# A change to a kernel

A Trainium2 kernel in raw Bass. Each change is traced through the code before it is run; then its result is given, and at the end why.

## The kernel

This version passes the check below. Parts that the changes do not touch are left out, as marked.

~~~python
from contextlib import ExitStack, contextmanager
import itertools
import numpy as np
import concourse.bass as bass
from concourse import mybir
def build_program(nc, t, out):
    f32, i32 = mybir.dt.float32, mybir.dt.int32
    ALU, ACT, AX = mybir.AluOpType, mybir.ActivationFunctionType, mybir.AxisListType
    ds = bass.ds
    P = 128
    N, D = t["x"].shape
    E, ED = t["edge_attr_16"].shape
    LAYERS = t["L1_gnn_W1"].shape[0]
    HEADS, DK = t["L0_gnn_rel_att"].shape[:2]
    J = 4
    CHUNK = J * P
    CHUNKS = -(-E // CHUNK)
    EP = CHUNKS * CHUNK
    WINDOWS = -(-N // P)
# ... lines 20 to 22 left out
    STEPS = CHUNKS + WINDOWS - 1
    LAST = STEPS
    assert STEPS % 2 == 0 and CHUNKS % 4 == 0 and WINDOWS % 2 == 1
    RING = 7
# ... lines 27 to 29 left out
    FH = J * HEADS
    AGGW = D + HEADS + 1
    COLS = D + HEADS + 1
    EPS = 1e-5
    FLOOR = -1.5e38
    CHUNK_, SLOT_, WIN_, GROUP_, END_ = (0, 255), (8, 7), (11, 63), (17, 7), (20, 1)
    UNROLL = 4
    BEFORE = 1
# ... lines 38 to 41 left out
    HALVES = ((0, 4), (4, 7))
    assert HALVES[-1][1] == GROUP
    N_ONEHOT = LAST + 2
    N_STEP = LAST + 1
    N_AGG = LAST + 1
    ctx = ExitStack()
    with ctx:
        def sb(name, shape, dt=f32):
            return ctx.enter_context(nc.sbuf_tensor(name, shape, dt))
        def pb(name, shape, dt=f32):
            return ctx.enter_context(nc.psum_tensor(name, shape, dt))
        def sem(name):
            return ctx.enter_context(nc.semaphore(name))
# ... lines 55 to 58 left out
        dst_d = dram("dst_padded", (EP,))
# ... lines 60 to 63 left out
        score_d = dram("scores_by_edge", (EP * HEADS,))
        weight_d = dram("weights_by_edge", (EP * HEADS,))
# ... lines 66 to 68 left out
        away_d = dram("distances_by_step", (2 * P, CHUNK))
# ... lines 70 to 72 left out
        sums = sb("sums", [P, max(WINDOWS * AGGW, kv_words)])
        agg = sums[:, 0:WINDOWS * AGGW].rearrange("p (w k) -> p w k", k=AGGW)
        kv_rows = sums[:, 0:kv_words].rearrange("p (s j d) -> p s j d", s=RING, j=J)
        score = sb("score", [P, CHUNKS, FH])
        q_res = sb("q_res", [P, WINDOWS + 1, D])
# ... lines 78 to 101 stand in the diff
        gate = sb("gate", [P, 2, J, D])
# ... lines 103 to 116 left out
        away_rows = nodes[:, 0:2 * CHUNK].rearrange("p (g e) -> p g e", g=2)
# ... lines 118 to 130 stand in the diff
        cmp = agg_words[:, 3 * FLAT:3 * FLAT + CHUNKS]
        dst_words = rows[:, :]
# ... lines 133 to 144 left out
        edge_nb = sb("edge_nb", [P, 2])
# ... lines 146 to 156 stand in the diff
        cnt = sb("cnt", [P, 3, 2])
# ... lines 158 to 164 left out
        word = sb("word", [P, 5, 2], i32)
        chunk_of = sb("chunk_of", [P, 2], i32)
        base_of = sb("base_of", [P, 2])
# ... lines 168 to 199 left out
        ends = sb("ends", [P, 4, HEADS])
# ... lines 201 to 204 left out
        ps_seg = [pb("ps_seg0", [P, 512]), pb("ps_seg1", [P, 512])]
        ps_big = [pb("ps_big0", [P, 512]), pb("ps_big1", [P, 512])]
        seg_banks = lambda k: ps_seg + ps_big if isinstance(k, int) and k == 1 else ps_seg
        ps_t = [pb("ps_t0", [P, 512]), pb("ps_t1", [P, 512])]
        ps_mm = [pb("ps_mm0", [P, 512]), pb("ps_mm1", [P, 512])]
        numbers = ps_mm[0][:, 0:P]
        nothing = ps_seg[0][:, 0:1]
        dst_loaded = sem("dst_loaded")
# ... lines 213 to 219 stand in the diff
        table_made = sem("table_made")
# ... lines 221 to 224 left out
        words_loaded = sem("words_loaded")
        away_fetched = sem("away_fetched")
        away_made = sem("away_made")
        away_stored = sem("away_stored")
        away_loaded = sem("away_loaded")
# ... lines 230 to 249 left out
        table_cleared = sem("table_cleared")
# ... lines 251 to 268 left out
        values_landed = [sem(f"values_landed{r}") for r in range(RING)]
        spilled = [sem(f"spilled{r}") for r in range(RING)]
# ... lines 271 to 274 left out
        onehot_ready = sem("onehot_ready")
        q_spread = sem("q_spread")
        products_made = sem("products_made")
        partial_made = sem("partial_made")
        score_added = sem("score_added")
        weighted = sem("weighted")
        ones_set = sem("ones_set")
        segsum_ready = sem("segsum_ready")
        agg_added = sem("agg_added")
# ... lines 284 to 286 left out
        agg_cleared = sem("agg_cleared")
# ... lines 288 to 294 stand in the diff
        deviation_used = sem("deviation_used")
# ... lines 296 to 305 left out
        scores_stored = sem("scores_stored")
        scores_flat = sem("scores_flat")
# ... lines 308 to 310 left out
        carry_row = sem("carry_row")
# ... lines 312 to 319 stand in the diff
        waits_alone = {e: sem(f"waits_alone_{e}") for e in ("pe", "act", "dve", "pool", "sp")}
# ... lines 321 to 326 left out
        sum_no = lambda k: k - 1
        WORD_LOADS = 11
        N_ODD = LAST // 2 + 1
        onehot_no = lambda k, s: k * N_ONEHOT + s + (1 if isinstance(k, int) and k == 0 else N_ODD - N_ONEHOT + 1)
        GROUPS = WINDOWS // GROUP
        def wait_alone(eng, name, semaphore, value):
            eng.wait_ge(semaphore, value).then_inc(waits_alone[name], 1)
# ... lines 334 to 349 left out
            def get(self, field, most, step=0):
                shift, mask = field
                value = (self.rows[self.at + step] >> shift) & mask
                return nc.s_assert_within(value, 0, most, skip_runtime_bounds_check_because="the table holds no more")
            def ends(self, step):
                return (self.rows[self.at + step] >> END_[0]) != 0
        def each_step(eng, name, body, after=None, buffers=2, behind=None, turns=(0, LAST // UNROLL)):
# ... lines 357 to 385 left out
        def each_turn(eng, name, table, columns, body, turns=(0, LAST // UNROLL)):
            def make_turn(i):
                regs = [eng.alloc_register(f"{name}_word{n}_{next(load_no)}") for n in range(columns.stop - columns.start)]
                eng.load(regs, table[0:1, ds(i, 1), columns].rearrange("a i n -> a (i n)"))
                body(i, [eng.snap(r, donate=True) for r in regs])
                for r in regs:
                    eng.free_register(r)
            begin, end = turns
            if end - begin == 1:
                make_turn(begin)
            else:
                with engine_loop(eng, begin, end) as i:
                    make_turn(i)
        @contextmanager
        def clamped(eng, words, least, most):
            regs = [eng.alloc_register(f"clamped{n}_{next(load_no)}") for n in range(len(words))]
            for r, value in zip(regs, words):
                eng.reg_alu(r, value, least, ALU.max)
            yield [up_to(eng.snap(r, donate=True), most) for r in regs]
            for r in regs:
                eng.free_register(r)
        def up_to(value, most):
            return nc.s_assert_within(value, 0, most, skip_runtime_bounds_check_because="the table holds no more")
# ... lines 409 to 423 left out
        def each_chunk(eng, slots, body):
            for r in range(slots):
                body(r, r, 0)
            with engine_loop(eng, 1, CHUNKS // slots - 1) as g:
                for r in range(slots):
                    body(g * slots + r, r, g)
            for r in range(slots):
                body(CHUNKS - slots + r, r, CHUNKS // slots - 1)
        def is_first(s):
            return isinstance(s, int) and s == 0
# ... lines 434 to 468 left out
        def _(sp):
# ... lines 470 to 493 left out
            with if_unsorted(sp, "sp"):
# ... lines 495 to 507 left out
# ... lines 508 to 515 stand in the diff
            sp.dma_start(steps[0:1, :], steps_d.rearrange("(a s) -> a s", a=1)).then_inc(steps_loaded, 16)
            sp.wait_ge(words_made, 1)
            sp.dma_start(words_d.rearrange("f (g p) -> p f g", p=P), word[:, :, :]).then_inc(words_stored, 16)
            sp.dma_start(tab_d[1].rearrange("(p w) d -> p (w d)", p=P),
                         score[:, :, :].rearrange("p c k -> p (c k)")[:, 0:WINDOWS * D]).then_inc(table_cleared, 16)
# ... lines 521 to 530 left out
            def store_scores(turn):
                sp.dma_start(by_chunk(score_d)[:, ds(turn * RING, RING), :], score[:, ds(turn * RING, RING), :])\
                    .then_inc(scores_stored, 16)
# ... lines 534 to 541 left out
            def chunk_pass(k, kind, read_sem, read_base, table=0, also=None):
# ... lines 543 to 574 left out
                wait_alone(sp, "sp", read_sem, read_base)
# ... lines 576 to 587 left out
                def make_turn(turn, half, more=True):
                    early = 0 if isinstance(turn, int) and turn == 1 else 1
                    freed, regs = load_free(turn * RING - (RING + early), RING + early)
                    for r in range(RING):
                        if kind == "scores":
                            wait_alone(sp, "sp", read_sem, freed[early + r])
                            sp.wait_ge(spilled[r], turn * 16).then_inc(slot_free, 1)
                        elif gathers:
                            sp.wait_ge(read_sem, freed[early + r] + read_base).then_inc(slot_free, 1)
# ... lines 597 to 602 stand in the diff
                                wait_alone(sp, "sp", score_added, freed[0])
# ... lines 604 to 614 left out
                if kind == "scores":
# ... lines 616 to 638 stand in the diff
                for to, source in (
                    (sum_words[0:1, :, 0:4], by_turn(SUM_, BEFORE, 4)),
                    (sum_words[0:1, :, 4:5], by_turn(ENDS_, 0, 1)),
                    (sum_words[0:1, :, 5:6], by_turn(ENDED_, 0, 1)),
                    (sum_words[0:1, :, 6:7], by_turn(ENDS_, UNROLL, 1)),
                    (sum_words[0:1, :, 7:8], by_turn(ENDED_, UNROLL, 1)),
                    (row_words[0:1, :, 0:4], by_turn(SLOTS_, BEFORE + 1, 4)),
                    (row_words[0:1, :, 4:5], by_turn(SLOTS_, BEFORE + 1 + UNROLL, 1)),
                    (row_words[0:1, :, 5:9], by_turn(COUNT_, BEFORE + 1, 4)),
                    (row_words[0:1, :, 9:10], by_turn(COUNT_, BEFORE + 1 + UNROLL, 1)),
                    (row_words[0:1, :, 10:11], by_turn(ENDS_, 0, 1)),
# ... lines 650 to 662 stand in the diff
# ... lines 663 to 675 left out
        def _(pool):
# ... lines 677 to 681 left out
# ... lines 682 to 689 stand in the diff
            nc.gpsimd.iota(step_id[:, :], [[P, 2]], base=0, channel_multiplier=1,
                           allow_small_or_imprecise_dtypes=True)
# ... lines 692 to 753 left out
# ... lines 754 to 763 stand in the diff
                    out=vals[:, r, :, 0:D].rearrange("p j (h d) -> p j h d", d=DK),
                    in0=vals[:, r, :, 0:D].rearrange("p j (h d) -> p j h d", d=DK),
# ... lines 766 to 774 stand in the diff
# ... lines 775 to 778 left out
        def _(pe):
            pe.sem_inc(node_turned, 1)
# ... lines 781 to 851 left out
# ... lines 852 to 868 stand in the diff
                for (a, b), source, bank in halves:
# ... lines 870 to 885 left out
            def attend_turn(g):
                turn_group(0, g, halves_u)
# ... lines 888 to 909 stand in the diff
# ... lines 910 to 917 left out
                def layer_sum(g):
                    sum_products(n, g, halves_u, lambda i: [(of_window(group_h, i), w2[:, :])],
# ... lines 920 to 928 stand in the diff
                                                start=n == 0, stop=n == 1)
                    last.then_inc(gates_added, 1)
# ... lines 931 to 940 left out
                add_gates(0, 0, mark_base)
# ... lines 942 to 948 stand in the diff
                    told = [pe.compute_val(i * UNROLL + add_base + (n + 1)) for n in range(1, UNROLL + 1)]
                    marked = [pe.compute_val(i * UNROLL + mark_base + n) for n in range(1, UNROLL + 1)]
# ... lines 951 to 953 left out
                    for n in range(1, UNROLL + 1):
# ... lines 955 to 961 stand in the diff
                        part = {1: layer_turn, 2: layer_hidden, 3: layer_sum}.get(n)
# ... lines 963 to 969 left out
            for i_conv in range(3):
# ... lines 971 to 982 left out
# ... lines 983 to 989 stand in the diff
                sum_rows(0, 0, onehot_no(k, 0))
                def conv_steps(i, words):
                    marked = [pe.compute_val(i * UNROLL + onehot_no(k, n)) for n in range(1, UNROLL + 1)]
# ... lines 993 to 1002 stand in the diff
                            with pe.If(words[10] != 0), clamped(pe, words[11:12], 0, GROUPS - 1) as group:
# ... lines 1004 to 1008 left out
        def _(act):
# ... lines 1010 to 1095 left out
            copies_u = [(group_t, ps_t[n], h) for n, h in enumerate(HALVES)]
            copies_self = [(self_t, ps_big[n], h) for n, h in enumerate(HALVES)]
            def copy_group(n, g, copies):
# ... lines 1099 to 1120 stand in the diff
                    last = nc.scalar.activation(h_res[:, ds(g * GROUP + i, 1), :].rearrange("p w d -> p (w d)"),
                                                x_res[:, ds(g * GROUP + i, 1), :].rearrange("p w d -> p (w d)"), ACT.Relu,
                                                bias=group_nmr[:, i:i + 1], scale=group_rstd[:, i:i + 1])
                last.then_inc(group_done, 1)
                wait_alone(act, "act", group_done, g + 1)
                act.sem_inc(deviation_used, 1)
                store_group(0, g, 0)
            def attend_group(g):
# ... lines 1129 to 1143 stand in the diff
                        act.wait_ge(node_mm1_ready, (l * GROUPS + g) * 2 + (h + 1))
                        nc.scalar.activation(group_h[:, a * P:b * P], ps_t[h][:, 0:(b - a) * P], ACT.Silu,
                                             bias=b1_col[:, 0:1]).then_inc(node_h_ready, 1)
# ... lines 1147 to 1184 left out
        def _(dve):
# ... lines 1186 to 1278 left out
            for v, group in ((1, end_f), (2, group_f)):
# ... lines 1280 to 1286 stand in the diff
            V.tensor_scalar(base_of[:, :], wf[:, 0, :], float(P), None, ALU.mult)
            V.tensor_copy(word[:, ENDED_, :], group_f).then_inc(words_made, 1)
# ... lines 1289 to 1310 left out
            def keep_qkv(w, b, turn):
# ... lines 1312 to 1317 left out
                V.tensor_tensor(kv_out[:, b, :], ps_big[u][:, D:3 * D],
# ... lines 1319 to 1326 stand in the diff
                                       dst_rows[:, ds(slot, 1), :].rearrange("p s (e j) -> p (s e) j", j=J),
                                       node_id[:, ds(w, 1)],
                                       nothing.rearrange("p (e j) -> p e j", j=1).to_broadcast([P, P, J]),
                                       ALU.subtract, ALU.is_equal).then_inc(onehot_ready, 1)
# ... lines 1331 to 1370 left out
            def add_skip(first, end):
                for g in range(first, end):
                    seven = slice(g * GROUP, (g + 1) * GROUP)
                    chain(V.scalar_tensor_tensor(group_y[:, :, :], h_res[:, seven, :], alpha[:, 1:2],
# ... lines 1375 to 1380 stand in the diff
            add_skip(0, EARLY)
            dve.wait_ge(scores_flat, 16)
# ... lines 1383 to 1406 left out
            for h in range(HEADS):
                chain(V.scalar_tensor_tensor(b_e[:, :, h], from_left, carry[:, 0, h:h + 1], b_e[:, :, h], ALU.add, ALU.max))
                chain(V.scalar_tensor_tensor(b_e[:, :, h], from_right, carry[:, 1, h:h + 1], b_e[:, :, h], ALU.add, ALU.max))
# ... lines 1410 to 1426 stand in the diff
                                       away[:, ds(at, J)].rearrange("p (j a) -> p j a", a=1).to_broadcast([P, J, P]),
                                       ALU.add, ALU.is_equal).then_inc(onehot_ready, 1)
            def sum_pass(k, start, finish, halves=2):
# ... lines 1430 to 1435 stand in the diff
                def end_group(g):
# ... lines 1437 to 1447 stand in the diff
                        V.tensor_tensor(mine, mine, ps_seg[(n - 1) % 2][:, 0:D], ALU.add).then_inc(agg_added, 1)
                        mark_step(at, (n + 1) % 2)
                    with dve.If(words[4] != 0), clamped(dve, words[5:6], 0, GROUPS - 1) as group:
                        end_group(group[0])
# ... lines 1452 to 1462 stand in the diff
            def summed(h, banks=ps_t):
                first, end = HALVES[h]
                return banks[h][:, 0:(end - first) * D].rearrange("p (w d) -> p w d", d=D)
            def win(a, w, width=D):
                return a[:, ds(w, 1), 0:width].rearrange("p w d -> p (w d)")
# ... lines 1468 to 1488 left out
            OPS_NORM = OPS_STATISTICS + 1
# ... lines 1490 to 1496 stand in the diff
                                grp(agg, g).rearrange("p w (h d) -> p w h d", d=DK),
                                rden[:, :, :].rearrange("p w (h a) -> p w h a", a=1).to_broadcast([P, GROUP, HEADS, DK]),
                                ALU.mult).then_inc(node_in_ready, 1)
            def add_attention(g):
                wait_alone(dve, "dve", node_mm2_ready, g * 2 + 2)
                do = Chain(dve, group_chain[0], g * OPS_ATT)
                for h in range(2):
                    last = V.scalar_tensor_tensor(of_half(x_res, g, h), summed(h, ps_t), alpha[:, 0:1], of_half(x_res, g, h),
                                                  ALU.mult, ALU.add)
                do(last, alone=True)
                dve.sem_inc(node_finished, 1)
                for i in range(GROUP):
                    last = V.bn_stats(group_stats[:, i, :], win(x_res, g * GROUP + i))
                do(last, alone=True)
            def finish_attention(g):
                do = Chain(dve, group_chain[0], g * OPS_ATT + 2)
                for i in range(GROUP):
                    last = V.bn_aggr(group_mv[:, i, :], group_stats[:, i, :])
                do(last, alone=True)
                inverse_root(do, group_root[:, 2, :], group_mv[:, :, 1], EPS, group_root[:, 0, :], group_root[:, 1, :])
                wait_alone(dve, "dve", deviation_used, g + 1)
                V.tensor_copy(group_rstd[:, :], group_root[:, 2, :])
# ... lines 1519 to 1552 stand in the diff
                k = l + L1_PASS
                def start_layer(g):
                    do = Chain(dve, group_chain[1], (l * GROUPS + g) * OPS_LAYER)
                    V.tensor_tensor(group_u, grp(h_res, g), grp(agg, g), ALU.add).then_inc(node_in_ready, 1)
# ... lines 1557 to 1636 left out
~~~

## The check

Each version is built for the chip and then run in the instruction-level simulator with its race detector on. The run must end, and the outputs must be finite and agree with the reference within bounds. A version can fail by a data race, a semaphore race, a deadlock, NaN or inf, wrong values, a read of memory that it has not written, or a refusal by the build. The simulator fills memory that was never written with NaN and refuses most reads of bytes that still belong to an earlier tile.

## Change 1, to the kernel above

~~~diff
--- before.py
+++ after.py
@@ -78,24 +78,24 @@
         scan_a = q_res[:, :, :].rearrange("p w d -> p (w d)")[:, 0:FLAT * HEADS]
         scan_b = sums[:, 0:FLAT * HEADS]
         rows = sb("rows", [P, RING * J * COLS])
-        ring = rows[:, 0:RING * CHUNK].rearrange("p (s j d) -> p s j d", s=RING, j=J)
+        SLOT = J * COLS
+        slots_of = lambda flat: flat[:, 0:RING * SLOT].rearrange("p (s k) -> p s k", s=RING)[:, :, 0:CHUNK]\
+            .rearrange("p s (j d) -> p s j d", j=J)
+        ring = slots_of(rows[:, :])
         dst_rows = rows[:, 0:RING * CHUNK].rearrange("p (s e) -> p s e", s=RING)
         vals = rows[:, :].rearrange("p (s j k) -> p s j k", s=RING, j=J)
-        gates = q_res[:, :, :].rearrange("p w d -> p (w d)")[:, 0:RING * J * D]\
-            .rearrange("p (s j d) -> p s j d", s=RING, j=J)
+        q_flat = q_res[:, :, :].rearrange("p w d -> p (w d)")
+        gates = slots_of(q_flat)
         assert D == P
         SUM_, SLOTS_, COUNT_, ENDS_, ENDED_ = range(5)
         TURNS_ = LAST // UNROLL
         SUM_WORDS, ROW_WORDS = 8, 12
-        q_flat = q_res[:, :, :].rearrange("p w d -> p (w d)")
-        away_at = RING * J * D
-        sum_words_at = away_at + (LAST + 2) * J
-        row_words_at = sum_words_at + TURNS_ * SUM_WORDS
-        assert row_words_at + TURNS_ * ROW_WORDS <= (WINDOWS + 1) * D
-        away = q_flat[:, away_at:sum_words_at]
-        sum_words = q_flat[0:1, sum_words_at:row_words_at].bitcast(i32).rearrange("a (i n) -> a i n", n=SUM_WORDS)
-        row_words = q_flat[0:1, row_words_at:row_words_at + TURNS_ * ROW_WORDS].bitcast(i32)\
+        away = sb("away", [P, (LAST + 3) * J])
+        early = sb("early", [P, TURNS_ * (SUM_WORDS + ROW_WORDS)])
+        sum_words = early[0:1, 0:TURNS_ * SUM_WORDS].bitcast(i32).rearrange("a (i n) -> a i n", n=SUM_WORDS)
+        row_words = early[0:1, TURNS_ * SUM_WORDS:TURNS_ * (SUM_WORDS + ROW_WORDS)].bitcast(i32)\
             .rearrange("a (i n) -> a i n", n=ROW_WORDS)
+        assert 4 * CHUNKS <= TURNS_ * (SUM_WORDS + ROW_WORDS)
         onehots = sb("onehots", [P, 4, J, P])
         onehot, msg = onehots[:, 0:2], onehots[:, 2:4]
         onehot_t = onehot
@@ -118,13 +118,11 @@
         assert 2 * CHUNK <= 2 * GROUP_WORDS
         prod = msg[:, 0, :, 0:D]
         part = sb("part", [P, 2, FH])
-        apart = sb("apart", [P, 2, J])
         group_nmr = sb("group_nmr", [P, GROUP])
         group_rstd = sb("group_rstd", [P, GROUP])
         attr_t = sb("attr_t", [P, 2, P])
         idx = sb("idx", [P, 2, RING, J], i32)
         ea_in = sb("ea_in", [P, 2, J * ED])
-        dst_ch = sb("dst_ch", [P, CHUNKS * J])
         agg_words = sums[:, :]
         int_flat = agg_words[:, 0:FLAT].bitcast(i32)
         src_flat = agg_words[:, FLAT:3 * FLAT].bitcast(i32).rearrange("p (t i) -> p t i", t=2)
@@ -146,11 +144,10 @@
         iota_f = sb("iota_f", [P, P])
         ident = sb("ident", [P, P])
         node_id = sb("node_id", [P, WINDOWS + 1])
-        win_base = sb("win_base", [P, WINDOWS + 1])
-        iota_chunk = sb("iota_chunk", [P, CHUNKS])
-        last_f = sb("last_f", [1, CHUNKS])
-        last_i = sb("last_i", [1, CHUNKS], i32)
-        last_step = sb("last_step", [1, CHUNKS])
+        iota_chunk = early[:, 0:CHUNKS]
+        last_f = early[0:1, CHUNKS:2 * CHUNKS]
+        last_i = early[0:1, 2 * CHUNKS:3 * CHUNKS].bitcast(i32)
+        last_step = early[0:1, 3 * CHUNKS:4 * CHUNKS]
         free_at = sb("free_at", [1, CHUNKS], i32)
         step_id = sb("step_id", [P, 2])
         sid = sb("sid", [P, 3, 2])
@@ -213,7 +210,6 @@
         consts_made = sem("consts_made")
         padded = sem("padded")
         padded_stored = sem("padded_stored")
-        dst_ch_loaded = sem("dst_ch_loaded")
         lasts_loaded = sem("lasts_loaded")
         lasts_made = sem("lasts_made")
         lasts_spread = sem("lasts_spread")
@@ -288,7 +284,6 @@
         agg_zeroed = sem("agg_zeroed")
         gates_added = sem("gates_added")
         msg_ready = sem("msg_ready")
-        apart_ready = sem("apart_ready")
         distance_ready = sem("distance_ready")
         even_ready = sem("even_ready")
         deviation_ready = sem("deviation_ready")
@@ -312,8 +307,7 @@
         shifted = sem("shifted")
         exp_ready = sem("exp_ready")
         weights_stored = sem("weights_stored")
-        first_weights_loaded = sem("first_weights_loaded")
-        weights_loaded = sem("weights_loaded")
+        weights_loaded = [sem("weights_loaded0"), sem("weights_loaded1")]
         ea_loaded = [sem("ea_loaded0"), sem("ea_loaded1")]
         ea_turned = sem("ea_turned")
         ea_copied = sem("ea_copied")
@@ -508,8 +502,6 @@
                 sp.wait_ge(sort_reloaded, 64)
             sp.dma_start(last_f[0:1, :], dst_d.rearrange("(a c i) -> a c i", a=1, i=CHUNK)[:, :, CHUNK - 1])\
                 .then_inc(lasts_loaded, 16)
-            sp.dma_start(dst_ch[:, :].rearrange("p (c j) -> p c j", j=J),
-                         dst_d.rearrange("(c p j) -> p c j", p=P, j=J)).then_inc(dst_ch_loaded, 16)
             sp.wait_ge(table_made, 1)
             sp.dma_start(steps_d.rearrange("(g p) -> p g", p=P), tabi[:, :]).then_inc(table_stored, 16)
             sp.wait_ge(table_stored, 16)
@@ -597,6 +589,8 @@
                         else:
                             wait_alone(sp, "sp", read_sem, freed[early + r] + read_base)
                         fill(turn * RING + r, r)
+                        if kind == "values" and r == 0 and more:
+                            load_weights(turn + 1, 1 - half)
                         if kind == "scores":
                             follow(turn, r)
                             if r == 1 and early:
@@ -616,23 +610,7 @@
                     tell_dst_row(RING - 1, TURNS - 1)
                     for r in range(RING - SPILL_LAG, RING):
                         spill((TURNS - 1) * RING + r, r, TURNS - 1)
-            sp.wait_ge(table_cleared, 16)
-            chunk_pass(0, "scores", products_made, 0)
-            for r in range(RING):
-                sp.wait_ge(spilled[r], 16 * (CHUNKS // RING))
-            sp.wait_ge(score_added, N_STEP)
-            store_scores(TURNS - 2)
-            store_scores(TURNS - 1)
-            sp.wait_ge(scores_stored, 16 * (CHUNKS // RING))
-            score_flat = score[:, :, :].rearrange("p c k -> p (c k)")
-            sp.dma_start(score_flat, flat(score_d)).then_inc(scores_flat, 16)
-            sp.wait_ge(exp_ready, HEADS)
-            sp.dma_start(flat(weight_d), scan_a).then_inc(weights_stored, 16)
-            sp.wait_ge(weights_stored, 16)
-            sp.dma_start(score[:, 0:RING, :], by_chunk(weight_d)[:, 0:RING, :]).then_inc(first_weights_loaded, 16)
             def load_words():
-                sp.wait_ge(away_made, 2)
-                sp.dma_start(away_d.rearrange("(g p) e -> p g e", p=P), away_rows[:, :, :]).then_inc(away_stored, 16)
                 sp.wait_ge(words_stored, 16)
                 by_turn = lambda field, first, count: words_d[field:field + 1, first:first + LAST]\
                     .rearrange("a (i n) -> a i n", n=UNROLL)[:, :, 0:count]
@@ -650,13 +628,29 @@
                     (row_words[0:1, :, 11:12], by_turn(ENDED_, 0, 1)),
                 ):
                     sp.dma_start(to, source).then_inc(words_loaded, 16)
-                sp.wait_ge(away_stored, 16)
-                sp.dma_start(away.rearrange("p (s j) -> p s j", j=J),
-                             away_d[BEFORE:BEFORE + LAST + 2, :].rearrange("s (p j) -> p s j", j=J)).then_inc(away_loaded, 16)
-            def load_weights():
-                load_words()
-                sp.dma_start(score[:, RING:CHUNKS, :], by_chunk(weight_d)[:, RING:CHUNKS, :]).then_inc(weights_loaded, 16)
-            chunk_pass(1, "values", segsum_ready, 0, also=load_weights)
+            sp.wait_ge(table_cleared, 16)
+            chunk_pass(0, "scores", products_made, 0, also=load_words)
+            for r in range(RING):
+                sp.wait_ge(spilled[r], 16 * (CHUNKS // RING))
+            sp.wait_ge(score_added, N_STEP)
+            store_scores(TURNS - 2)
+            store_scores(TURNS - 1)
+            sp.wait_ge(scores_stored, 16 * (CHUNKS // RING))
+            score_flat = score[:, :, :].rearrange("p c k -> p (c k)")
+            sp.dma_start(score_flat, flat(score_d)).then_inc(scores_flat, 16)
+            sp.wait_ge(away_made, 2)
+            sp.dma_start(away_d.rearrange("(g p) e -> p g e", p=P), away_rows[:, :, :]).then_inc(away_stored, 16)
+            sp.wait_ge(away_stored, 16)
+            sp.dma_start(away[:, :].rearrange("p (s j) -> p s j", j=J),
+                         away_d[BEFORE:BEFORE + LAST + 3, :].rearrange("s (p j) -> p s j", j=J)).then_inc(away_loaded, 16)
+            sp.wait_ge(exp_ready, HEADS)
+            sp.dma_start(flat(weight_d), scan_a).then_inc(weights_stored, 16)
+            sp.wait_ge(weights_stored, 16)
+            def load_weights(turn, half):
+                sp.dma_start(score[:, ds(turn * RING, RING), :], by_chunk(weight_d)[:, ds(turn * RING, RING), :])\
+                    .then_inc(weights_loaded[half], 16)
+            load_weights(0, 0)
+            chunk_pass(1, "values", segsum_ready, 0, also=lambda: load_weights(1, 1))
             def layer_loads(l):
                 one = lambda a: a[ds(l, 1)]
                 sp.dma_start(w1[:, :], one(t["L1_gnn_W1"]).rearrange("l a b -> (l a) b")).then_inc(layer_weights, 16)
@@ -682,8 +676,6 @@
             nc.gpsimd.iota(iota_f[:, :], [[1, P]], base=0, channel_multiplier=0,
                            allow_small_or_imprecise_dtypes=True)
             nc.gpsimd.iota(node_id[:, :], [[P, WINDOWS + 1]], base=0, channel_multiplier=1,
-                           allow_small_or_imprecise_dtypes=True)
-            nc.gpsimd.iota(win_base[:, :], [[P, WINDOWS + 1]], base=0, channel_multiplier=0,
                            allow_small_or_imprecise_dtypes=True)
             nc.gpsimd.iota(iota_chunk[:, :], [[1, CHUNKS]], base=0, channel_multiplier=0,
                            allow_small_or_imprecise_dtypes=True)
@@ -754,10 +746,14 @@
             for g in range(2):
                 pool.indirect_dma_start(away_rows[:, g, :], None, dst_d.rearrange("(c e) -> c e", e=CHUNK),
                                         bass.IndirectOffsetOnAxis(ap=chunk_of[:, g:g + 1], axis=0)).then_inc(away_fetched, 16)
-            pool.wait_ge(first_weights_loaded, 16)
+            for r in range(RING):
+                wait_alone(pool, "pool", spilled[r], 16 * (CHUNKS // RING))
             nc.gpsimd.memset(vals[:, :, :, D + HEADS:COLS], 1.0).then_inc(ones_set, 1)
-            def weigh(c, r, turn):
-                wait_alone(pool, "pool", values_landed[r], (turn + 1) * 16)
+            def weigh(c, n, pair):
+                half, r = divmod(n, RING)
+                if r == 0:
+                    wait_alone(pool, "pool", weights_loaded[half], (pair + 1) * 16)
+                wait_alone(pool, "pool", values_landed[r], (pair * 2 + half + 1) * 16)
                 nc.gpsimd.tensor_copy(vals[:, r, :, D:D + HEADS],
                                       score[:, ds(c, 1), :].rearrange("p c (j h) -> p (c j) h", h=HEADS))
                 nc.gpsimd.tensor_tensor(
@@ -766,9 +762,7 @@
                     in1=score[:, ds(c, 1), :].rearrange("p c (j h a) -> p (c j) h a", h=HEADS, a=1)
                         .to_broadcast([P, J, HEADS, DK]),
                     op=ALU.mult).then_inc(weighted, 1)
-                if isinstance(c, int) and c == RING - 1:
-                    pool.wait_ge(weights_loaded, 16)
-            each_chunk(pool, RING, weigh)
+            each_chunk(pool, 2 * RING, weigh)
             pool.wait_ge(weighted, CHUNKS)
             tables = tab_d.rearrange("t n d -> (t n) d")
             with pool.Fori(0, LAYERS) as l:
@@ -852,17 +846,6 @@
             for n in range(2):
                 last = nc.tensor.transpose(ps_mm[1][:, n * HEADS:(n + 1) * HEADS], chain_c[:, n, :], ident[0:HEADS, 0:HEADS])
             last.then_inc(ends_turned, 1)
-            def sum_segments(k, s, u, row, width, rhs, ready, ready_at):
-                if not (isinstance(k, int) and k == 1):
-                    pe.wait_ge(onehot_ready, onehot_no(k, s))
-                for sem_, at in zip(ready, ready_at):
-                    pe.wait_ge(sem_, at)
-                banks = seg_banks(k)
-                if len(banks) > 2 and not (isinstance(s, int) and s < len(banks)):
-                    pe.wait_ge(agg_added, s - 3)
-                for j in range(J):
-                    last = nc.tensor.matmul(banks[u % len(banks)][:, 0:width], onehots[:, u, j, :], rhs(j), start=j == 0, stop=j == J - 1)
-                last.then_inc(segsum_ready, 1)
             def turn_group(n, g, halves):
                 wait_alone(pe, "pe", node_in_ready, n * GROUPS + g + 1)
                 wait_alone(pe, "pe", node_t_ready, (n * GROUPS + g) * 2 + (g * (len(halves) - 2) + 1))
@@ -888,22 +871,34 @@
             def attend_sum(g):
                 sum_products(0, g, halves_u, lambda i: [(of_window(group_t, i), w_out[:, :])],
                              lambda h: wait_alone(pe, "pe", node_t_ready, g * 2 + (h + 2)))
-            def attend(s, u, turn, row):
-                slot = row.get(SLOT_, RING - 1)
-                if u % 2 == 0:
-                    pe.wait_ge(even_ready, turn + 1)
-                else:
-                    pe.wait_ge(onehot_ready, N_ONEHOT + turn + 1)
-                sum_segments(1, s, u, row, COLS, lambda j: vals[:, ds(slot, 1), j, :].rearrange("p s k -> p (s k)"),
-                             (weighted,), (row.get(CHUNK_, CHUNKS - 1) + 1,))
-            pe.wait_ge(ones_set, 1)
-            for turns in ((0, 1), (1, LAST // UNROLL)):
-                each_step(pe, "pe", attend, buffers=4, behind={1: attend_turn, 2: attend_sum}, turns=turns)
+            pe.wait_ge(words_loaded, 16 * WORD_LOADS)
+            def chunk_words(flat_, slot, first, count):
+                return flat_[:, ds(slot + first, count)]
+            def sum_weighted(slot, u, marked_by, marked):
+                pe.wait_ge(marked_by, marked)
+                for j in range(J):
+                    last = nc.tensor.matmul((ps_seg + ps_big)[u][:, 0:COLS], onehots[:, u, j, :], chunk_words(rows, slot, j * COLS, COLS),
+                                            start=j == 0, stop=j == J - 1)
+                last.then_inc(segsum_ready, 1)
+            def attend_steps(i, words):
+                marked = [pe.compute_val(i * (UNROLL // 2) + (N_ONEHOT + 1 if n % 2 else 1) + n // 2) for n in range(1, UNROLL + 1)]
+                with clamped(pe, words[5:5 + UNROLL], 1, CHUNKS) as counts:
+                    for n in range(1, UNROLL + 1):
+                        slot = up_to(words[n - 1], (RING - 1) * SLOT)
+                        pe.wait_ge(weighted, counts[n - 1])
+                        for j in range(J):
+                            pe.lower_ap(chunk_words(rows, slot, j * COLS, COLS))
+                        sum_weighted(slot, n % 4, onehot_ready if n % 2 else even_ready, marked[n - 1])
+                        part = {1: attend_turn, 2: attend_sum}.get(n)
+                        if part is not None:
+                            with pe.If(words[10] != 0), clamped(pe, words[11:12], 0, GROUPS - 1) as group:
+                                part(group[0])
+            wait_alone(pe, "pe", ones_set, 1)
+            wait_alone(pe, "pe", weighted, 1)
+            sum_weighted(0, 0, even_ready, 1)
+            each_turn(pe, "pe", row_words, slice(0, 12), attend_steps)
             attend_turn(GROUPS - 1)
             attend_sum(GROUPS - 1)
-            pe.wait_ge(words_loaded, 16 * WORD_LOADS)
-            def chunk_words(tile_, slot, first, count):
-                return tile_.rearrange("p s j d -> p (s j d)")[:, ds(slot + first, count)]
             with pe.Fori(0, LAYERS) as l:
                 k = l + L1_PASS
                 n = l + 1
@@ -920,9 +915,9 @@
                                  lambda h: wait_alone(pe, "pe", node_h_ready, (l * GROUPS + g) * 2 + (h + 1)))
                 add_base = pe.snap(l * N_STEP)
                 def add_gates(slot, u, marked):
-                    for source in (gates, ring):
+                    for source in (q_flat, rows):
                         pe.lower_ap(chunk_words(source, slot, 0, CHUNK))
-                    for n, source in enumerate((gates, ring)):
+                    for n, source in enumerate((q_flat, rows)):
                         if n == 1:
                             pe.wait_ge(onehot_ready, marked)
                         last = nc.tensor.matmul(ps_big[u][:, :], ident[:, :], chunk_words(source, slot, 0, CHUNK),
@@ -942,7 +937,7 @@
                 def first_step(i, words):
                     with clamped(pe, words[5:6], 1, CHUNKS) as counts:
                         pe.wait_ge(rows_ready, row_base + counts[0])
-                        add_gates(up_to(words[0], (RING - 1) * CHUNK), 1, mark_base)
+                        add_gates(up_to(words[0], (RING - 1) * SLOT), 1, mark_base)
                     sum_messages(0, add_base + 1)
                 each_turn(pe, "pe", row_words, slice(0, 8), first_step, (0, 1))
                 def layer_steps(i, words, more):
@@ -955,7 +950,7 @@
                         u = n % 2
                         if more or n < UNROLL:
                             pe.wait_ge(rows_ready, landed[n - 1])
-                            add_gates(up_to(words[n], (RING - 1) * CHUNK), 1 - u, marked[n - 1])
+                            add_gates(up_to(words[n], (RING - 1) * SLOT), 1 - u, marked[n - 1])
                         else:
                             wait_alone(pe, "pe", onehot_ready, marked[n - 1])
                         sum_messages(u, told[n - 1])
@@ -983,7 +978,7 @@
                 def sum_rows(slot, u, marked):
                     pe.wait_ge(onehot_ready, marked)
                     for j in range(J):
-                        last = nc.tensor.matmul(ps_seg[u][:, 0:D], onehots[:, u, j, :], chunk_words(ring, slot, j * D, D),
+                        last = nc.tensor.matmul(ps_seg[u][:, 0:D], onehots[:, u, j, :], chunk_words(rows, slot, j * D, D),
                                                 start=j == 0, stop=j == J - 1)
                     last.then_inc(segsum_ready, 1)
                 pe.wait_ge(rows_ready, n_conv * CHUNKS + 1)
@@ -993,10 +988,10 @@
                     with clamped(pe, words[5:5 + UNROLL], 1, CHUNKS) as counts:
                         landed = [pe.compute_val(c + n_conv * CHUNKS) for c in counts]
                     for n in range(1, UNROLL + 1):
-                        slot = up_to(words[n - 1], (RING - 1) * CHUNK)
+                        slot = up_to(words[n - 1], (RING - 1) * SLOT)
                         pe.wait_ge(rows_ready, landed[n - 1])
                         for j in range(J):
-                            pe.lower_ap(chunk_words(ring, slot, j * D, D))
+                            pe.lower_ap(chunk_words(rows, slot, j * D, D))
                         sum_rows(slot, n % 2, marked[n - 1])
                         part = {1: conv_turn, 2: conv_sum}.get(n)
                         if part is not None:
@@ -1099,22 +1094,26 @@
                 for m, (to, bank, (a, b)) in enumerate(copies):
                     act.wait_ge(node_turned, (n * GROUPS + g) * 2 + (g * (len(copies) - 2) + (m + 2)))
                     nc.scalar.copy(to[:, a * P:b * P], bank[:, 0:(b - a) * P]).then_inc(node_t_ready, 1)
-            def mark_even(at, u, c, w):
-                b = u // 2
-                nc.scalar.activation(apart[:, b, :], dst_ch[:, ds(c * J, J)], ACT.Identity, bias=win_base[:, ds(w, 1)],
-                                     scale=-1.0).then_inc(apart_ready, 1)
-                wait_alone(act, "act", apart_ready, at)
+            def mark_even(first, u, marked):
                 for j in range(J):
-                    last = nc.scalar.activation(onehots[:, u, j, :], iota_f[:, :], ACT.Abs, bias=apart[:, b, j:j + 1])
+                    act.lower_ap(away[:, ds(first + j, 1)])
+                for j in range(J):
+                    last = nc.scalar.activation(onehots[:, u, j, :], iota_f[:, :], ACT.Abs, bias=away[:, ds(first + j, 1)], scale=-1.0)
                 last.then_inc(distance_ready, 1)
-                wait_alone(act, "act", distance_ready, at)
+                act.wait_ge(distance_ready, marked)
                 nc.scalar.activation(onehots[:, u, :, :], onehots[:, u, :, :], ACT.Relu, bias=1.0, scale=-1.0)\
                     .then_inc(even_ready, 1)
-            def mark(s, u, turn, row):
-                if u % 2 == 0:
-                    if not is_first(s):
-                        wait_alone(act, "act", segsum_ready, s - 1)
-                    mark_even(turn + 2, (u + 2) % 4, row.get(CHUNK_, CHUNKS - 1, 2), row.get(WIN_, WINDOWS, 2))
+            def mark_steps(i, words):
+                for n in range(1, UNROLL + 1):
+                    if n % 2 == 0:
+                        act.wait_ge(segsum_ready, i * UNROLL + (n - 1))
+                        mark_even(i * (UNROLL * J) + (n + 2) * J, (n + 2) % 4, i * (UNROLL // 2) + (n // 2 + 2))
+                    if n == 2:
+                        with act.If(words[0] != 0), clamped(act, words[1:2], 0, GROUPS - 1) as group:
+                            copy_group(0, group[0], copies_u)
+                    if n == 3:
+                        with act.If(words[0] != 0), clamped(act, words[1:2], 0, GROUPS - 1) as group:
+                            attend_group(group[0])
             def finish_and_store(g):
                 wait_alone(act, "act", deviation_ready, g + 1)
                 for i in range(GROUP):
@@ -1129,15 +1128,17 @@
                 with act.If(g != 0):
                     finish_and_store(one_before(g, GROUPS))
             act.sem_inc(deviation_used, 1)
-            mark_even(1, 0, 0, 0)
+            act.wait_ge(away_loaded, 16)
+            act.wait_ge(words_loaded, 16 * WORD_LOADS)
+            mark_even(0, 0, 1)
+            mark_even(2 * J, 2, 2)
             nc.scalar.copy(agg[:, :, :], zero_col[:, :].rearrange("p (a b) -> p a b", a=1)
                            .to_broadcast([P, WINDOWS, AGGW])).then_inc(agg_zeroed, 1)
-            each_step(act, "act", mark, buffers=4, behind={2: lambda g: copy_group(0, g, copies_u), 3: attend_group})
+            each_turn(act, "act", row_words, slice(10, 12), mark_steps)
             finish_and_store(GROUPS - 2)
             copy_group(0, GROUPS - 1, copies_u)
             finish_and_store(GROUPS - 1)
             nc.scalar.activation(silu_of_zero[:, 1:2], zero_col[:, :], ACT.Silu)
-            act.wait_ge(words_loaded, 16 * WORD_LOADS)
             with act.Fori(0, LAYERS) as l:
                 def hidden(g):
                     for h, (a, b) in enumerate(HALVES):
@@ -1280,7 +1281,7 @@
                 divide(wf[:, v, :], GROUP, group, pos_f[:, v, :])
             chain(V.tensor_tensor(end_f, end_f, group_f, ALU.subtract))
             V.tensor_scalar(word[:, SUM_, :], wf[:, 0, :], float(AGGW), None, ALU.mult)
-            V.tensor_scalar(word[:, SLOTS_, :], slot_f, float(CHUNK), None, ALU.mult)
+            V.tensor_scalar(word[:, SLOTS_, :], slot_f, float(SLOT), None, ALU.mult)
             V.tensor_scalar(word[:, COUNT_, :], cf[:, 0, :], 1.0, None, ALU.add)
             V.tensor_copy(word[:, ENDS_, :], end_f)
             V.tensor_copy(chunk_of[:, :], cf[:, 0, :])
@@ -1319,8 +1320,6 @@
                                 b_qkv[:, 1:3, :].rearrange("p a d -> p (a d)"), ALU.add).then_inc(qkv_kept, 1)
             each_window_by_four(dve, keep_qkv)
             dve.wait_ge(steps_loaded, 16)
-            dve.wait_ge(dst_ch_loaded, 16)
-            dst_of = lambda c: dst_ch[:, ds(c * J, J)]
             def mark_nodes(s, u, c, slot, w):
                 dve.wait_ge(dst_row_ready, c + 1)
                 V.scalar_tensor_tensor(onehot_t[:, u, :, :].rearrange("p j e -> p e j"),
@@ -1375,6 +1374,10 @@
                                                  b_out[:, :].rearrange("p (a d) -> p a d", a=1).to_broadcast([P, GROUP, D]),
                                                  ALU.mult, ALU.add))
                     chain(V.tensor_tensor(x_res[:, seven, :], x_res[:, seven, :], group_y[:, :, :], ALU.add))
+            dve.wait_ge(away_fetched, 32)
+            for g in range(2):
+                V.tensor_scalar(away_rows[:, g, :], away_rows[:, g, :], base_of[:, g:g + 1], None, ALU.subtract)\
+                    .then_inc(away_made, 1)
             dve.wait_ge(h0_kept, WINDOWS)
             for b in range(2):
                 dve.wait_ge(gate_stored[b], (CHUNKS // 2 + 1) * 16)
@@ -1410,17 +1413,7 @@
                 V.tensor_tensor(a_e[:, :, h], score_e[:, :, h], b_e[:, :, h], ALU.subtract).then_inc(shifted, 1)
             dve.wait_ge(shifted, HEADS)
             add_skip(EARLY, GROUPS)
-            dve.wait_ge(away_fetched, 32)
-            for g in range(2):
-                V.tensor_scalar(away_rows[:, g, :], away_rows[:, g, :], base_of[:, g:g + 1], None, ALU.subtract)\
-                    .then_inc(away_made, 1)
             chain(V.tensor_copy(numbers, iota_f[:, :]))
-            def mark_edges(k, s, u, c, w):
-                V.scalar_tensor_tensor(onehots[:, u, :, :],
-                                       numbers.rearrange("p (a n) -> p a n", a=1).to_broadcast([P, J, P]),
-                                       win_base[:, ds(w, 1)],
-                                       dst_of(c).rearrange("p (j a) -> p j a", a=1).to_broadcast([P, J, P]),
-                                       ALU.add, ALU.is_equal).then_inc(onehot_ready, 1)
             def mark_step(at, u):
                 V.scalar_tensor_tensor(onehots[:, u, :, :],
                                        numbers.rearrange("p (a n) -> p a n", a=1).to_broadcast([P, J, P]), 0.0,
@@ -1430,6 +1423,7 @@
                 n_ = sum_no(k)
                 base = dve.snap(n_ * N_STEP)
                 wait_alone(dve, "dve", agg_cleared, n_ * GROUPS)
+                dve.sem_inc(agg_added, 1)
                 dve.wait_ge(segsum_ready, base)
                 mark_step(0, 0)
                 mark_step(J, 1)
@@ -1437,11 +1431,11 @@
                     wait_alone(dve, "dve", node_mm2_ready, (n_ * GROUPS + g) * 2 + 2)
                     finish(g)
                 def steps_of(i, words):
-                    upto = [dve.compute_val(i * UNROLL + base + n) for n in range(UNROLL + 1)]
+                    upto = [dve.compute_val(i * UNROLL + base + n) for n in range(UNROLL + 2)]
                     for n in range(1, UNROLL + 1):
                         mine = sums[:, ds(up_to(words[n - 1], (WINDOWS - 1) * AGGW), D)]
                         at = i * (UNROLL * J) + (n + 1) * J
-                        dve.wait_ge(agg_added, upto[n - 1])
+                        dve.wait_ge(agg_added, upto[n])
                         dve.lower_ap(mine)
                         dve.lower_ap(away[:, ds(at, J)])
                         dve.wait_ge(segsum_ready, upto[n])
@@ -1452,11 +1446,10 @@
                     with dve.If(words[6] != 0), clamped(dve, words[7:8], 0, GROUPS - 1) as group:
                         g = group[0]
                         wait_alone(dve, "dve", node_turned, (n_ * GROUPS + g) * 2 + (g * (halves - 2) + 1))
-                        wait_alone(dve, "dve", agg_added, upto[UNROLL])
+                        wait_alone(dve, "dve", agg_added, upto[UNROLL + 1])
                         start(g)
                 each_turn(dve, "dve", sum_words, slice(0, 8), steps_of)
                 end_group(GROUPS - 1)
-                dve.sem_inc(agg_added, 1)
             def of_half(a, g, h):
                 first, end = HALVES[h]
                 return a[:, ds(g * GROUP + first, end - first), :]
@@ -1490,7 +1483,6 @@
             OPS_ATT = 1 + OPS_STATISTICS
             def start_attention(g):
                 do = Chain(dve, att_chain, g * 2)
-                wait_alone(dve, "dve", away_stored, 16)
                 do(V.tensor_scalar(rden[:, :, :], agg[:, ds(g * GROUP, GROUP), D:D + HEADS], 1e-30, None, ALU.max), alone=True)
                 do(V.reciprocal(rden[:, :, :], rden[:, :, :]), alone=True)
                 V.tensor_tensor(group_u.rearrange("p w (h d) -> p w h d", d=DK),
@@ -1519,34 +1511,37 @@
                 V.scalar_tensor_tensor(group_nmr[:, :], group_mv[:, :, 0], -1.0, group_root[:, 2, :], ALU.mult, ALU.mult)\
                     .then_inc(deviation_ready, 1)
                 assert 2 + do.n == OPS_ATT
-            dve.wait_ge(segsum_ready, sum_no(1) * N_STEP)
-            def mark_ahead(s, u, row, n):
-                mark_edges(1, s + n, (u + n) % 4, row.get(CHUNK_, CHUNKS - 1, n), row.get(WIN_, WINDOWS, n))
-            def attend(s, u, turn, row):
-                if is_first(s):
-                    mark_ahead(s, u, row, 1)
-                if u % 2 == 1:
-                    mark_ahead(s, u, row, 2)
-                if not is_first(s):
-                    dve.wait_ge(segsum_ready, s)
-                    dve.wait_ge(agg_added, s - 1)
-                    mine = win(agg, row.get(WIN_, WINDOWS - 1, -1), AGGW)
-                    V.tensor_tensor(mine, mine, seg_banks(1)[(u - 1) % len(seg_banks(1))][:, 0:AGGW], ALU.add).then_inc(agg_added, 1)
-            def after_attend(s, row):
-                with dve.If(row.ends(-1 - UNROLL)):
-                    finish_attention(row.get(GROUP_, GROUPS - 1, -1 - UNROLL))
-                with dve.If(row.ends(-1)):
-                    g = row.get(GROUP_, GROUPS - 1, -1)
+            def attend_steps(i, words):
+                upto = [dve.compute_val(i * UNROLL + n) for n in range(1, UNROLL + 2)]
+                for n in range(1, UNROLL + 1):
+                    mine = sums[:, ds(up_to(words[n - 1], (WINDOWS - 1) * AGGW), AGGW)]
+                    at = i * (UNROLL * J) + (n + 2) * J
+                    dve.wait_ge(agg_added, upto[n - 1])
+                    dve.lower_ap(mine)
+                    if n % 2 == 1:
+                        dve.lower_ap(away[:, ds(at, J)])
+                    dve.wait_ge(segsum_ready, upto[n - 1])
+                    V.tensor_tensor(mine, mine, (ps_seg + ps_big)[(n - 1) % 4][:, 0:AGGW], ALU.add).then_inc(agg_added, 1)
+                    if n % 2 == 1:
+                        mark_step(at, (n + 2) % 4)
+                    if n == 3:
+                        with dve.If(words[4] != 0), clamped(dve, words[5:6], 0, GROUPS - 1) as group:
+                            add_attention(group[0])
+                with dve.If(words[4] != 0), clamped(dve, words[5:6], 0, GROUPS - 1) as group:
+                    finish_attention(group[0])
+                with dve.If(words[6] != 0), clamped(dve, words[7:8], 0, GROUPS - 1) as group:
+                    g = group[0]
                     wait_alone(dve, "dve", node_turned, g * 2 + 1)
-                    wait_alone(dve, "dve", agg_added, s)
+                    wait_alone(dve, "dve", agg_added, upto[UNROLL])
                     start_attention(g)
+            dve.wait_ge(words_loaded, 16 * WORD_LOADS)
+            dve.wait_ge(away_loaded, 16)
             wait_alone(dve, "dve", agg_zeroed, 1)
-            each_step(dve, "dve", attend, after_attend, buffers=4, behind={3: add_attention})
+            dve.sem_inc(agg_added, 1)
+            mark_step(J, 1)
+            each_turn(dve, "dve", sum_words, slice(0, 8), attend_steps)
             add_attention(GROUPS - 1)
             finish_attention(GROUPS - 1)
-            dve.sem_inc(agg_added, 1)
-            dve.wait_ge(words_loaded, 16 * WORD_LOADS)
-            dve.wait_ge(away_loaded, 16)
             inverse_root(chain, dinv[:, :], agg[:, :, D + HEADS], 1.0, root_all[:, 0, :], root_all[:, 1, :])
             OPS_LAYER, OPS_RESIDUAL = OPS_STATISTICS + 4, 1 + OPS_NORM + 1
             with dve.Fori(0, LAYERS) as l:
~~~

### Trace

1. Hunks in order.
 - `ring` and `gates` take slot stride `SLOT = J*COLS`. `away` and `early` become tensors of their own. `iota_chunk` and `last_*` alias `early`.
 - `apart`, `dst_ch`, `win_base` and their semaphores go.
 - `weights_loaded` becomes a pair, and weights load turn by turn.
 - `load_words` moves into pass 0. `away_d` is stored and loaded before pass 1, one step longer.
 - Pool: the `first_weights_loaded` wait becomes waits on `spilled[r]`; `weigh` runs over 14 chunks.
 - PE: `attend` becomes `attend_steps`, without a wait on `agg_added`. Slots index `rows` and `q_flat`.
 - ACT: `mark_even` reads `away`; `each_turn` replaces `each_step`.
 - DVE: `SLOTS_` is scaled by `SLOT`, `away_made` comes earlier, `each_turn` replaces `each_step` in the attend loop, and the `agg_added` bump moves from the end of a pass to its start.

2. Slot layout. `rows` holds 7·`SLOT` words. `slots_of` takes the first 512 of each slot, and `V.tensor_scalar(word[:, SLOTS_, :], slot_f, float(SLOT)...)` gives the same stride. PE bounds are `(RING - 1) * SLOT` and all printed PE users now take `rows` or `q_flat`. For `vals`, slot s row j lies at s·SLOT + j·COLS, which matches `chunk_words(rows, slot, j * COLS, COLS)`. For the convolutions, j·D inside the slot matches `ring`. Closed.

3. Is `away` long enough? ACT reads `i*16 + (n+2)*4`; at the last turn with n=4 that is step LAST+2, hence LAST+3 steps, the allocated size. The DMA takes rows 1 to LAST+3 of 256. The shapes are not printed; with 196 chunks and 49 windows LAST is 244 and row 247 exists. ACT computes |−iota + away|, then relu(1−that): 1 exactly at the destination. The bias is a `[P,1]` SBUF operand, legal for ScalarE.

4. Do the marks count correctly? ACT marks steps 0 and 2 (`even_ready` 1, 2). Turn 0 marks step 4 at 3 and step 6 at 4. PE in turn 0 waits 2 for n=2 and 3 for n=4. DVE marks step 1 up front, step 3 at n=1 and step 5 at n=3; PE waits N_ONEHOT+1 and N_ONEHOT+2. At turn 5, n=4 (step 24), PE wants 5·2+1+2 = 13, the 13th even mark. Total odd marks are 1 + LAST/2 = `N_ODD`, which keeps the later `onehot_no` base.

5. One-hot buffers. ACT writes step s+2 over step s−2 after `segsum_ready` reaches i·4+n−1 = s−1, which means step s−2 is summed. DVE writes step s+2 after s. `distance_ready` counts 1, 2, then i·2+3 and i·2+4, matching `marked`. Closed by those waits.

6. PSUM banks without the `agg_added` wait. Step s reuses the bank of step s−4. For s=4 (even), PE has already run step 3, gated by DVE's mark of step 3, which DVE issues after adding step 0. For s=5, the mark of 5 follows the add of step 2, beyond step 1. For s=LAST, the mark of LAST−1 follows the add of LAST−4. VectorE is a strict FIFO per the Trainium skill on the tensor engine, and the mark carries the increment. Bank × quadrant collisions are avoided by the same chain.

7. `agg_added`. One bump, then LAST adds, gives N_STEP. First add waits `upto[0]`=1; the fourth waits 4; `start_attention` waits `upto[4]` = 5, four adds plus the bump. In `sum_pass`, `range(UNROLL + 2)` supplies index 5. The middle turn i=10 wants base+41 before its first add: 40 adds and the bump. Pass boundaries go through `agg_cleared`. Any other consumer stands in lines left out.

8. Weights. Turn 0 goes to semaphore 0, turn 1 to semaphore 1 through `also`. In turn t at r=0, turn t+1 loads on `1 - half`, after `segsum_ready` frees a chunk of turn t−1. That sum needed `weighted`, for which pool had already waited on the same parity. So each increment follows the wait on the one before. `weigh` with pair 1, n=7 waits half 1 for 32 and `values_landed[0]` for 64: turn 3, the fourth landing. Loop lines passing `half` and `more` are left out.

9. Words in `early`. `load_words` waits `words_stored`, itself after `words_made`. The words derive from the table built with `iota_chunk` and `last_*`, so those reads appear earlier on DVE; the maker of `free_at` is left out. Eleven loads still match `WORD_LOADS`. PE, ACT and DVE each wait on `words_loaded` before register loads. The size assert is 784 ≤ 61·20 on the example shape.

10. Away rows. `start_attention` loses its `away_stored` wait. DVE now waits `away_loaded` first, which SP issues after `away_stored`, so `group_u` cannot overwrite the source.

11. Memset of ones. Old: after `first_weights_loaded`, hence after all score work. New: after `spilled[r]` only. `dst_rows` aliases `rows`, and DVE reads it in `mark_nodes`. Does spilling imply those reads ended? The make-turn code waits both `products_made` and `spilled`, which suggests a spill need not follow the products. Whether pool had waited on score work earlier, in lines 692 to 753, is left out. Printed lines neither close it nor show a reader still pending.

12. Space. Example: added 3952 + 4880 = 8832 B; removed 32 + 3136 + 200 + 784 + 2352 = 6504 B. Growth is about 2.3 KB; no total can be formed.

13. Weighing. Counts, banks and slots line up in every traced trip. The riskiest new access is the memset over `dst_rows`, ordered only by `spilled` and pool's unseen earlier waits; a data race there is the leading alternative. The bank reuse by PE is closed by `mark_step` after the add. The forecast is a pass, with that race as the reservation.

Verdict before the run: it passes the check (chance of passing: 62 in 100).

### Result

The version failed with a data race.

~~~text
RaceCondition: Single-core race (core 0)
WRITE(rows) without proper synchronization with prior op READ(rows) which is DVE instruction #1207, but this WRITE is only synchronized with DVE instructions through #1204.
Prior Instruction I-9252 : DVE TensorScalarPtr out=[dt.float32@onehots_set+512:[[2048, 128], [1, 128], [128, 4]]] in=[dt.float32@rows_set:R[DVE_tmp_9261][[3836, 128], [1, 512]], dt.float32@node_id_set:R[DVE_tmp_9269][[50, 128], [1, 1]], dt.float32@ps_seg0_set:[[512, 128], [0, 128], [0, 4]]] op0=AluOpType.subtract reverse0=False op1=AluOpType.is_equal reverse1=False apply_transpose=False is_tensor_scalar_addr=False is_scalar_tensor_tensor=True is_tensor_tensor_scan=False negate_second_output=False  update:S[onehot_ready]++1
Current Instruction I-3007 :  PL Memset out=[dt.float32@rows_set+136:[[3836, 128], [137, 28]]] mode=Const constant=1065353216  update:S[ones_set]++1
~~~

## Trying a fix

Step 11 found it: the `ones_set` memset on Pool overwrites words of `rows` while `mark_nodes` (DVE #1207) still reads `dst_rows`; the `spilled[r]` waits order it only through DVE #1204. Repair: wait for `away_made`, which DVE raises after its score pass.

~~~diff
--- before.py
+++ after.py
@@ -749,4 +749,5 @@
             for r in range(RING):
                 wait_alone(pool, "pool", spilled[r], 16 * (CHUNKS // RING))
+            wait_alone(pool, "pool", away_made, 2)
             nc.gpsimd.memset(vals[:, :, :, D + HEADS:COLS], 1.0).then_inc(ones_set, 1)
             def weigh(c, n, pair):
~~~

Both `away_made` increments follow every `mark_nodes` in DVE order, because the score pass lies before `add_skip`. DVE needs `away_fetched`, whose two DMAs Pool issues before this wait, so no cycle of waits appears. No count or space total changes. The remaining risk is a fault in pass 1 or later that this race hid, such as a left-out consumer of `agg_added`. A pass is more likely than not. Chance of passing: 77 in 100.

The patched version failed with a data race.

~~~text
RaceCondition: Single-core race (core 0)
READ(rows) without proper synchronization with prior op WRITE(rows) which is Pool instruction #859, but this READ is only synchronized with Pool instructions through #72.
Prior Instruction I-3008 :  PL Memset out=[dt.float32@rows_set+136:[[3836, 128], [137, 28]]] mode=Const constant=1065353216  update:S[ones_set]++1
Current Instruction I-9437 : DVE TensorScalarPtr wait:S[scores_flat]>=16 out=[dt.float32@q_res_set:[[6400, 128], [1, 784]]] in=[dt.float32@rows_set:[[3836, 128], [1, 784]], -150000000000000000000000000000000000000, dt.float32@score_set:[[6272, 128], [8, 784]]] op0=AluOpType.add reverse0=False op1=AluOpType.max reverse1=False apply_transpose=False is_tensor_scalar_addr=False is_scalar_tensor_tensor=True is_tensor_tensor_scan=True negate_second_output=False 
~~~

### A second try, on top of the first

The first fault is gone, but the first patch fell short: it named too early an event. The message pairs Pool #859, the `ones_set` memset, with a later DVE scan that waits `scores_flat` for 16 and reads 784 words of `rows`, #859 being the write; DVE is ordered only behind Pool #72. `rows` thus carries scan input too. DVE raises `away_made` before `add_skip(0, EARLY)` and before the wait on `scores_flat`, so Pool may write the ones before the scan. The kernel avoided this with `first_weights_loaded`: SP loaded weights only after `exp_ready` and `weights_stored`. The repair must place the memset behind the scans. `weights_loaded[0]` at 16 is that load's successor, issued behind the same two waits, so it replaces `away_made`.

~~~diff
--- before.py
+++ after.py
@@ -749,5 +749,5 @@
             for r in range(RING):
                 wait_alone(pool, "pool", spilled[r], 16 * (CHUNKS // RING))
-            wait_alone(pool, "pool", away_made, 2)
+            wait_alone(pool, "pool", weights_loaded[0], 16)
             nc.gpsimd.memset(vals[:, :, :, D + HEADS:COLS], 1.0).then_inc(ones_set, 1)
             def weigh(c, n, pair):
~~~

The first weight load follows the exponentials, which likely need every `shifted` difference and so every scan, as in the passing kernel. Pool waits for the same 16 again in `weigh`; the next load on this semaphore follows a `segsum_ready` that needed `weighted`, so no increment races. Nothing SP needs for the load follows the memset, so no deadlock appears. Pass 1 has not yet been reached and could still hide a fault. Chance of passing: 77 in 100.

The patched version passed the check.

The run confirms that `weights_loaded[0]` at 16 cures both races the messages showed; the patched version was not run on a chip. The change's turn-by-turn loading stays. The memset gives up running beside the scans, an overlap that was unsafe. The remaining `spilled[r]` loop on Pool adds no order before the memset, since SP passes the same waits before that load. Two points rested on left-out lines: that the exponentials cover every scan and, in the first try, that every `mark_nodes` comes before `away_made` on DVE.

## Why change 1 failed

A write to aliased memory must follow the last read under every alias: here, among others, the marks of the score pass and, later, the scan behind `scores_flat`. `first_weights_loaded` covered both, behind `score_added`, `exp_ready` and `weights_stored`. The Trainium skill's architecture overview gives the rule: engines run independently unless a semaphore orders them.

On a chip, a destination number replaced by 1.0 gives a wrong one-hot (not run).

The trace in hindsight. Step 11 reached the right place and did not follow it through. It said the printed lines do not "show a reader still pending", and step 13 forecast a pass. That put the burden the wrong way round: the removed wait was the printed one that ordered the memset after the DVE reads, so its replacement had to be shown to do the same.

The printed tail shows `tell_dst_row(RING - 1, TURNS - 1)` directly followed by the loop of `spill(...)`, while `mark_nodes` starts only at `dst_row_ready`. SP itself, after its `spilled[r]` waits, still needs `sp.wait_ge(score_added, N_STEP)`, a sign that spills do not stand for finished score steps.

The trace and the first try both missed a second reader of `rows`, the DVE scan. Its line is left out, but the removed wait also lay behind `exp_ready`, which was a reason to ask what else it had protected. The patched version restores that order. The recounts of steps 4 to 7 hold.

To carry over. When a wait before a write to aliased memory is replaced by an earlier one, list the readers and writers under every alias, in every phase that the old wait covered, and find what orders each of them before the write. A finished store does not by itself prove that another engine has finished reading the aliased memory.
